# A change to a kernel

A Trainium2 kernel in Tile. Each change is traced through the code before it is run; then its result is given, and at the end why.

## The inputs

From the reference program:

~~~python
kernel_name = 'mk_adj_seq_d2_adj_512_3ed22e'
def setup_inputs(seed: int = 0):
    np.random.seed(seed)
    _w = jnp.asarray
    def _rec_inputs():
        import jax
        import jax.numpy as jnp
        _gk = jax.random.key(seed)
        x = 7.22e-05 + 1 * jax.random.normal(jax.random.fold_in(_gk, 1), (64, 256, 512), jnp.float32)
        _a = jax.random.bernoulli(jax.random.fold_in(_gk, 2), 0.03125, (64, 256, 256))
        _a = jnp.logical_or(_a, jnp.swapaxes(_a, -1, -2))
        _a = jnp.logical_or(_a, jnp.eye(256, dtype=bool))
        _af = _a.astype(jnp.float32)
        adj = _af
        return x, adj
    x, adj = _rec_inputs()
    def _L0_gnn_setup():
        import jax, jax.numpy as jnp
        import numpy as np
        BS, N, H = (8, 2048, 512)
        NEG_INF = -1000000000.0
        LEAKY_SLOPE = 0.01
        key = jax.random.key(seed)
        ks = jax.random.split(key, 8)
        feats = jax.random.normal(ks[0], (BS, N, H), dtype=jnp.float32)
        adj = jax.random.randint(ks[1], (BS, N, N), 0, 2).astype(jnp.float32)
        adj = jnp.maximum(adj, jnp.eye(N, dtype=jnp.float32)[None])
        s = 1.0 / np.sqrt(H)
        return {'feats': feats, 'adj_mat': adj, 'fc_w': jax.random.normal(ks[2], (H, H), dtype=jnp.float32) * s, 'fc_b': jax.random.normal(ks[3], (H,), dtype=jnp.float32) * s, 'q_w': jax.random.normal(ks[4], (1, H), dtype=jnp.float32) * s, 'q_b': jax.random.normal(ks[5], (1,), dtype=jnp.float32) * s, 'k_w': jax.random.normal(ks[6], (1, H), dtype=jnp.float32) * s, 'k_b': jax.random.normal(ks[7], (1,), dtype=jnp.float32) * s}
    _L0_gnn_all = _L0_gnn_setup()
    _L0_gnn_in = {k: v for k, v in _L0_gnn_all.items() if k in ('fc_w', 'fc_b', 'q_w', 'q_b', 'k_w', 'k_b', )}
    del _L0_gnn_all
    def _L1_gnn_setup():
        import jax, jax.numpy as jnp
        import numpy as np
        NUM_HEADS = 8
        EPS = 1e-09
        key = jax.random.key(seed)
        ks = jax.random.split(key, 8)
        B, N, D = (2, 2048, 512)
        s = 1.0 / np.sqrt(D)
        x = jax.random.normal(ks[0], (B, N, D), dtype=jnp.float32)
        adjacency = jax.random.uniform(ks[1], (B, N, N), dtype=jnp.float32)
        W_q = jax.random.normal(ks[2], (D, D), dtype=jnp.float32) * s
        W_k = jax.random.normal(ks[3], (D, D), dtype=jnp.float32) * s
        W_v = jax.random.normal(ks[4], (D, D), dtype=jnp.float32) * s
        b_q = jnp.zeros((D,), jnp.float32)
        b_k = jnp.zeros((D,), jnp.float32)
        b_v = jnp.zeros((D,), jnp.float32)
        w_g = jax.random.normal(ks[5], (2 * D,), dtype=jnp.float32) * (1.0 / np.sqrt(2 * D))
        b_g = jnp.zeros((), jnp.float32)
        return {'x': x, 'adjacency': adjacency, 'W_q': W_q, 'b_q': b_q, 'W_k': W_k, 'b_k': b_k, 'W_v': W_v, 'b_v': b_v, 'w_g': w_g, 'b_g': b_g}
    _L1_gnn_all = _L1_gnn_setup()
    _L1_gnn_in = {k: v for k, v in _L1_gnn_all.items() if k in ('W_q', 'b_q', 'W_k', 'b_k', 'W_v', 'b_v', 'w_g', 'b_g', )}
    del _L1_gnn_all
    return {
        "x": x,
        "adj": adj,
        "L0_gnn_fc_w": _L0_gnn_in["fc_w"],
        "L0_gnn_fc_b": _L0_gnn_in["fc_b"],
        "L0_gnn_q_w": _L0_gnn_in["q_w"],
        "L0_gnn_q_b": _L0_gnn_in["q_b"],
        "L0_gnn_k_w": _L0_gnn_in["k_w"],
        "L0_gnn_k_b": _L0_gnn_in["k_b"],
        "L1_gnn_W_q": _L1_gnn_in["W_q"],
        "L1_gnn_b_q": _L1_gnn_in["b_q"],
        "L1_gnn_W_k": _L1_gnn_in["W_k"],
        "L1_gnn_b_k": _L1_gnn_in["b_k"],
        "L1_gnn_W_v": _L1_gnn_in["W_v"],
        "L1_gnn_b_v": _L1_gnn_in["b_v"],
        "L1_gnn_w_g": _L1_gnn_in["w_g"],
        "L1_gnn_b_g": _L1_gnn_in["b_g"],
    }
~~~

## The kernel

This version passes the check below. Parts that the changes do not touch are left out, as marked.

~~~python
from contextlib import ExitStack
import concourse.bass as bass
import concourse.tile as tile
from concourse import act_sets
from concourse import mybir
from concourse.bass import ts
from concourse.masks import make_identity
from concourse._compat import with_exitstack
F32 = mybir.dt.float32
I32 = mybir.dt.int32
AF = mybir.ActivationFunctionType
ALU = mybir.AluOpType
AX = mybir.AxisListType
ENGINES = {getattr(mybir.EngineType, e) for e in ("PE", "DVE", "Activation", "Pool", "SP")}
P = 128
LOWEST = -3.4028234663852886e38
R_LOW, R_HIGH = 1e-20, 1e25
@with_exitstack
def kernel_body(
    ctx: ExitStack,
    tc: tile.TileContext,
    x: bass.AP,
# ... lines 23 to 38 left out
):
    nc = tc.nc
    NB, N, D = x.shape
    NH = 8
    HD = D // NH
    B = 32
    RS = P // 4
    NC = D // P
    TPG = N // P
    GP = 2
    T = GP * TPG
    TOK = GP * N
    NG = NB // GP
    SCALE = 1.0 / HD**0.5
    HALF = D // 2
# ... lines 54 to 56 left out
    const = ctx.enter_context(tc.tile_pool(name="const", bufs=1))
# ... lines 58 to 63 left out
    ident = const.tile([P, P], F32, tag="ident", name="ident")
    make_identity(nc, ident)
    eps = const.tile([P, 1], F32, tag="eps", name="eps")
    nc.gpsimd.memset(eps, 1e-9)
    minus = const.tile([P, 1], F32, tag="minus", name="minus")
    nc.gpsimd.memset(minus, -1.0)
    def column(src, tag, pool=const, q=nc.sync):
        t = pool.tile([P, NC], F32, tag=tag, name=tag)
        q.dma_start(t, src.rearrange("(c p) -> p c", p=P))
        return t
    def row(src, tag, pool=const):
        n = src.shape[0]
        t = pool.tile([P, n], F32, tag=tag, name=tag)
        nc.sync.dma_start(t, src.unsqueeze(0).to_broadcast([P, n]))
        return t
    def weights(src, tag, pool):
        t = pool.tile([P, NC, D], F32, tag=tag, name=tag)
        nc.sync.dma_start(t, src.rearrange("(c p) d -> p c d", p=P))
        return t
    def transposed_weights(w, pool, psum, copy):
        t = pool.tile([P, NC, D], F32, tag="fcT", name="fcT")
        for hc in range(NC):
            pt = psum.tile([P, 512], F32, tag="bank", name=f"pfc_{hc}")
            for oc in range(NC):
                nc.tensor.transpose(pt[:, ts(oc, P)], w[:, oc, ts(hc, P)], ident)
            copy(t[:, hc, :], pt)
        return t
    wk_row = const.tile([P, D], F32, tag="wk_row", name="wk_row")
    wq_row = const.tile([P, D], F32, tag="wq_row", name="wq_row")
    kqc = const.tile([P, 1], F32, tag="kqc", name="kqc")
    NR = 4
    recip0 = const.tile([P, NG, T], F32, tag="recip0", name="recip0")
    recip1 = const.tile([P, NR, GP, NC, N // B], F32, tag="recip1", name="recip1")
    def fast():
        main = ExitStack()
        with main:
            one = main.enter_context(tc.tile_pool(name="one", bufs=1))
            wts = main.enter_context(tc.tile_pool(name="wts", bufs=1))
            two = main.enter_context(tc.tile_pool(name="two", bufs=2))
            four = main.enter_context(tc.tile_pool(name="four", bufs=4))
            six = main.enter_context(tc.tile_pool(name="six", bufs=6))
            ps = main.enter_context(
                tc.tile_pool(name="ps", bufs=4, space=bass.MemoryType.PSUM)
            )
            psc = main.enter_context(
                tc.tile_pool(name="psc", bufs=2, space=bass.MemoryType.PSUM)
            )
            def bank(name):
                return ps.tile([P, 512], F32, tag="bank", name=name)
            def pair(name):
                return psc.tile([P, 2, 512], F32, tag="pair", name=name)
            dram = main.enter_context(
                tc.tile_pool(name="dram", bufs=2, space=bass.MemoryType.DRAM)
            )
            drams = main.enter_context(
                tc.tile_pool(name="drams", bufs=4, space=bass.MemoryType.DRAM)
            )
            def load_adj(g):
                a_sb = one.tile([P, TPG, GP * N // B, B], F32, tag="adj", name=f"adj_{g}")
                src = af[ts(g, TOK), :].rearrange(
                    "(b r) (j q c) -> q r j b c", r=B, q=P // B, c=B
                )
                for q in range(P // B):
                    nc.sync.dma_start(a_sb[q * B : (q + 1) * B], src[q])
                return a_sb
            def load_x(g):
                x_sb = one.tile([P, T, D], F32, tag="x", name=f"x_{g}")
                nc.sync.dma_start(x_sb, xf[ts(g, TOK), :].rearrange("(t p) d -> p t d", p=P))
                return x_sb
            ones = const.tile([P, 2, RS], F32, tag="ones", name="ones")
# ... lines 134 to 136 left out
            every = const.tile([P, P], F32, tag="every", name="every")
# ... lines 138 to 141 left out
            fc_nat = one.tile([P, T, D], F32, tag="xT", name="fc_nat")
            for c in range(NC):
                nc.scalar.dma_start(fc_nat[:, c, :], fc_w[ts(c, P), :])
            def rows_of_chunks(vectors, name, tag):
                t = one.tile([NC * len(vectors), P], F32, tag=tag, name=name)
                for n, v in enumerate(vectors):
                    nc.sync.dma_start(t[n * NC : (n + 1) * NC, :], v.rearrange("(c p) -> c p", p=P))
                return t
# ... lines 150 to 155 left out
            cols_0 = const.tile([P, 3 * NC], F32, tag="cols_0", name="cols_0")
            cols_1 = const.tile([P, 2 * NC], F32, tag="cols_1", name="cols_1")
            qw_col, kw_col, fcb_col = (cols_0[:, ts(n, NC)] for n in range(3))
            bq_col, bv_col = (cols_1[:, ts(n, NC)] for n in range(2))
            def columns(rows, cols, name):
                n = rows.shape[0]
                pt = bank(name)
                nc.tensor.transpose(pt[:, 0:n], rows, ident[0:n, 0:n])
                nc.vector.tensor_copy(cols, pt[:, 0:n])
# ... lines 165 to 168 left out
            def rows_of_x():
                pr = bank("rows_qk")[0:2, :]
                for oc in range(NC):
                    nc.tensor.matmul(
                        pr, lhsT=cols_0[:, oc : oc + NC + 1 : NC], rhs=fc_nat[:, oc, :],
                        start=(oc == 0), stop=(oc == NC - 1),
                    )
                rows = one.tile([2, D], F32, tag="junk", name="rows_qk_sb")
                nc.scalar.copy(rows, pr)
                return rows
            def spread_rows(rows):
                for n, dst in enumerate((wq_row, wk_row)):
                    pt = bank(f"row_{n}")
                    nc.tensor.matmul(
                        pt, lhsT=ident[0:2, n : n + 1].to_broadcast([2, P]), rhs=rows,
                        start=True, stop=True,
                    )
                    nc.scalar.copy(dst, pt)
            def constant():
                both = two.tile([P, NC], F32, tag="c", name="qk_col")
                part = two.tile([P, 2, T], F32, tag="kq", name="qk_fcb")
# ... lines 190 to 200 left out
            def constants_of_projections():
# ... lines 202 to 210 left out
                rows = two.tile([P, HALF], F32, tag="xt", name="pc_rows")
                nc.scalar.copy(rows, pc)
                def add():
                    pt = bank("pct")
                    for m in range(2):
                        nc.tensor.transpose(pt[:, ts(m, P)], rows[:, ts(m, P)], ident)
                    cols = pt[:, 0 : 2 * P].rearrange("p (m n r) -> p n m r", m=2, r=RS)
                    for n, col in enumerate((bq_col, bq_col, bv_col, bv_col)):
                        half = col[:, ts(n % 2, 2)]
                        nc.vector.tensor_tensor(half, half, cols[:, n, :, 0], ALU.add)
                    nc.vector.tensor_tensor(bv_col, bv_col, fcb_col, ALU.add)
                return add
            def block(w, r, c):
                return w[:, 2 * r : 2 * r + 2, c * HALF : (c + 1) * HALF]
            def blocks_of_weights(w, name):
                a11, a12, a21, a22 = (block(w, f, o) for o, f in ((0, 0), (0, 1), (1, 0), (1, 1)))
                s = wts.tile([P, 3, 2, HALF], F32, tag=f"{name}_s", name=f"{name}_s")
                a_w[name] = {1: a11, 2: a12, 3: s[:, 2], 4: a22, 5: a21, 6: s[:, 0], 7: s[:, 1]}
                return [
                    lambda: nc.vector.tensor_tensor(s[:, 1], a11, a21, ALU.subtract),
                    lambda: nc.vector.tensor_tensor(a21, a21, a22, ALU.add),
                    lambda: nc.vector.tensor_tensor(s[:, 0], a21, a11, ALU.subtract),
                    lambda: nc.vector.tensor_tensor(s[:, 2], a12, s[:, 0], ALU.subtract),
                ]
            def blocks_of_tokens(xT, name):
                b11, b12, b21, b22 = (block(xT, f, k) for f, k in ((0, 0), (0, 1), (1, 0), (1, 1)))
                s = one.tile([P, 4, 2, N], F32, tag="tb", name=name)
                sums = ((b12, b11), (b22, s[:, 0]), (b22, b12), (b21, s[:, 1]))
                def issue(n):
                    nc.vector.tensor_tensor(s[:, n], *sums[n], ALU.subtract)
                return {1: b11, 2: b21, 3: b22, 4: s[:, 3], 5: s[:, 0], 6: s[:, 1], 7: s[:, 2]}, issue
            def blocks_of_x1(xp, name):
                def by_pieces(b):
                    return b.rearrange("p (a n m) -> p a n m", a=P // B, m=B)
                def by_chunks(b):
                    return b.rearrange("p (t c n) -> p c t n", t=TPG, c=2)
                def place(b):
                    return b.rearrange("p (n a m) -> p a n m", a=P // B, m=B)
                b11, b12, b21, b22 = (xp[:, f, k] for f, k in ((0, 0), (0, 1), (1, 0), (1, 1)))
                s = one.tile([P, 4, TPG * HALF], F32, tag="tb", name=name)
# ... lines 251 to 253 left out
                xc = one.tile([P, 3, TPG * HALF], F32, tag="xT", name=f"{name}_c")
                def issue(n):
                    nc.vector.tensor_tensor(t[n], *sums[n], ALU.subtract)
                def copy(n):
                    nc.scalar.copy(place(xc[:, n]), (given[0], given[2], given[3])[n])
                def moving(b):
                    return b.rearrange("p (a t c m) -> p c t a m", a=P // B, t=TPG, m=B)
# ... lines 261 to 265 left out
            class Product:
                scores = False
                def __init__(self, name, a, b, out, rows, bias=None):
                    self.name, self.a, self.b, self.out = name, a, b, out
                    self.rows, self.bias = rows, bias
# ... lines 271 to 285 left out
                def fresh(self, n, scores=False):
                    name = f"{self.name}_{n}"
                    dst = (pair(name)[:, 0] if scores else bank(name)).rearrange(
                        "p (m k) -> p m k", m=2
                    )
                    self.add(n, dst, True)
                    return dst
                def read(self, dst, src, o):
                    if self.bias is None:
                        nc.scalar.copy(dst, src)
                        return
                    for m in range(2):
                        nc.scalar.activation(
                            dst[:, m], src[:, m], AF.Identity,
                            bias=self.bias[:, 2 * o + m : 2 * o + m + 1],
                        )
                def keep(self, src, o, n):
                    s = four.tile([P, 2, HALF], F32, tag="s", name=f"{self.name}_s{n}")
                    self.read(s, src, o)
                    return s
                def sum(self, o, k, src, s):
                    nc.vector.tensor_tensor(self.out(o, k), src, s, ALU.add)
                def p1(self):
                    self.r = self.fresh(1)
                def keep_1(self):
                    self.s1 = self.keep(self.r, 0, 1)
                def p2(self):
                    self.r1 = self.fresh(2)
                def sum_00(self):
                    self.sum(0, 0, self.r1, self.s1)
                def p6(self):
                    self.add(6, self.r, False)
                    self.s2 = self.keep(self.r, 1, 2)
                def p7(self):
                    self.r2 = self.fresh(7, self.scores)
                def p5(self):
                    self.add(5, self.r, False)
                    self.s4 = self.keep(self.r, 1, 4)
                def sum_11(self):
                    self.sum(1, 1, self.r2, self.s4)
                def p3(self):
                    self.add(3, self.r, False)
                    self.read(self.out(0, 1), self.r, 0)
                def p4(self):
                    self.add(4, self.r2, False)
                def sum_10(self):
                    self.sum(1, 0, self.r2, self.s2)
            class Mixed(Product):
                def __init__(self, name, a, b, out, r):
                    super().__init__(name, a, b, out, True)
                    self.recip = r
                def keep(self, src, o, n):
                    k = n // 4
                    s = four.tile([P, 2, HALF], F32, tag="s", name=f"{self.name}_s{n}")
                    for m in range(2):
                        nc.scalar.mul(s[:, m], src[:, m], self.recip[:, TPG * k + m : TPG * k + m + 1])
                    nc.gpsimd.tensor_tensor(s, s, self.out(o, k), ALU.add)
                    return s
                def sum(self, o, k, src, s):
                    dst = self.out(o, k)
                    for m in range(2):
                        nc.vector.scalar_tensor_tensor(
                            dst[:, m], src[:, m], self.recip[:, TPG * k + m : TPG * k + m + 1],
                            s[:, m], ALU.mult, ALU.add,
                        )
                def p3(self):
                    self.add(3, self.r, False)
                def sum_01(self):
                    self.sum(0, 1, self.r, self.out(0, 1))
            def dot_rows(src, w_row, init, dst, name):
                junk = one.tile([P, D], F32, tag="junk", name=name)
                nc.vector.tensor_tensor_reduce(
                    out=junk, in0=src, in1=w_row, scale=1.0, scalar=init,
                    op0=ALU.mult, op1=ALU.add, accum_out=dst,
                )
            v_all = one.tile([P, T, D], F32, tag="v", name="v")
            class Group:
                def __init__(self, g):
                    self.g = g
                    self.kq = two.tile([P, 2, T], F32, tag="kq", name=f"kq_{g}")
                def load_adj(self):
                    self.a = load_adj(self.g)
                def load_x(self):
                    self.x = load_x(self.g)
                def dot_k(self, t):
                    dot_rows(
                        self.x[:, t, :], wk_row, kqc, self.kq[:, 0, t : t + 1], f"jk_{self.g}_{t}"
                    )
                def dot_q(self, t):
                    dot_rows(
                        self.x[:, t, :], wq_row, 0.0, self.kq[:, 1, t : t + 1], f"jq_{self.g}_{t}"
                    )
                def adjt(self, mask=False):
                    g = self.g
                    self.am = two.tile([P, TPG, GP, N], F32, tag="am", name=f"am_{g}")
                    self.e0 = one.tile([P, TPG, GP, N], F32, tag="e0", name=f"e0_{g}")
                    flat = "p j g i -> p (j g i)"
                    am, e0 = self.am.rearrange(flat), self.e0.rearrange(flat)
                    nc.vector.transpose(am, self.a.rearrange("p j b c -> p (j b c)"))
                    if mask:
                        nc.vector.tensor_scalar(e0, am, 1.0, 1e9, ALU.subtract, ALU.mult)
                def mask(self):
                    flat = "p j g i -> p (j g i)"
                    am, e0 = self.am.rearrange(flat), self.e0.rearrange(flat)
                    nc.scalar.activation(e0, am, AF.Identity, bias=minus)
                    nc.scalar.mul(e0, e0, 1e9)
                def add_eps(self):
                    am = self.am.rearrange("p j g i -> p (j g i)")
                    nc.scalar.activation(am, am, AF.Identity, bias=eps)
                def queries(self):
                    pt = bank(f"qrow_{self.g}")
                    for t in range(T):
                        nc.tensor.transpose(
                            pt[:, ts(t, P)], self.kq[:, 1, t : t + 1].to_broadcast([P, P]),
                            ident,
                        )
                    self.qrow = one.tile([P, P, T], F32, tag="qrow", name=f"qrow_{self.g}")
                    nc.scalar.copy(self.qrow.rearrange("p n t -> p t n"), pt.rearrange("p (t n) -> p t n", t=T))
                def spread(self):
                    q = dram.tile([TOK], F32, tag="q", name=f"q_{self.g}")
                    nc.sync.dma_start(q.rearrange("(p t) -> p t", p=P), self.kq[:, 1, :])
                    self.qrow = one.tile([P, P, T], F32, tag="qrow", name=f"qrow_{self.g}")
                    nc.sync.dma_start(
                        self.qrow.rearrange("p n t -> p (n t)"),
                        q.unsqueeze(0).to_broadcast([P, TOK]),
                    )
                def weights(self, jc):
                    e = self.e0[:, jc].rearrange("p g i -> p (g i)")
                    for gr in range(GP):
                        t = gr * TPG + jc
                        eg = self.e0[:, jc, gr].rearrange("p (t n) -> p t n", t=TPG)
                        nc.vector.scalar_tensor_tensor(
                            eg, self.qrow[:, :, ts(gr, TPG)].rearrange("p n t -> p t n"),
                            self.kq[:, 0, t : t + 1], eg, ALU.add, ALU.add,
                        )
                    nc.vector.scalar_tensor_tensor(e, e, 0.01, e, ALU.mult, ALU.max)
                    nc.scalar.activation(e, e, AF.Exp)
                def add_tiles(self):
                    self.es0 = two.tile([P, TOK], F32, tag="xt", name=f"es0_{self.g}")
                    e0, es0 = self.e0, self.es0.rearrange("p (g i) -> p g i", g=GP)
                    nc.vector.tensor_tensor(es0, e0[:, 0], e0[:, 1], ALU.add)
                def parts_0(self):
                    turned = two.tile([P, TOK], F32, tag="xt", name=f"es0t_{self.g}")
                    self.part0 = one.tile([P, TOK // B], F32, tag="part0", name=f"part0_{self.g}")
                    nc.vector.transpose(turned, self.es0)
                    nc.vector.tensor_reduce(
                        self.part0, turned.rearrange("p (m c) -> p m c", c=B), AX.X, ALU.add
                    )
                def recip(self):
                    pt = bank(f"rc_{self.g}")[:, 0 : TOK // B]
                    nc.tensor.matmul(pt, lhsT=every, rhs=self.part0, start=True, stop=True)
                    tot = one.tile([P, T], F32, tag="tot0", name=f"tot0_{self.g}")
                    for q in range(P // B):
                        rows = slice(q * B, (q + 1) * B)
                        nc.scalar.copy(
                            tot[rows, :], pt[rows, :].rearrange("p (t q) -> p q t", q=P // B)[:, q]
                        )
                    nc.vector.reciprocal(recip0[:, self.g, :], tot)
                def sums(self):
                    sm = bank(f"sm0_{self.g}")[:, 0:P]
                    for jc in range(TPG):
                        for t in range(T):
                            gr, ic = divmod(t, TPG)
                            nc.tensor.matmul(
                                sm[ts(t, RS), :], lhsT=ones[:, 0, :], rhs=self.e0[:, jc, gr, ts(ic, P)],
                                start=(jc == 0), stop=(jc == TPG - 1), tile_position=(0, t * RS),
                            )
                    self.sms = one.tile([P, P], F32, tag="sms", name=f"sms_{self.g}")
                    nc.scalar.copy(self.sms, sm)
                def recip_of_sums(self):
                    pt = bank(f"rc_{self.g}")[:, 0:P]
                    nc.tensor.transpose(pt, self.sms, ident)
                    nc.vector.reciprocal(
                        recip0[:, self.g, :], pt.rearrange("p (t r) -> p t r", t=T)[:, :, 0]
                    )
                def mix(self, c):
                    g = self.g
                    if c == 0:
                        def of_tokens(src):
                            return lambda o, k: src[
                                :, TPG * k : TPG * (k + 1), o * HALF : (o + 1) * HALF
                            ]
                        self.yT = one.tile([P, NC, TOK], F32, tag="xT", name=f"yT_{g}")
                        b, self.ysum = blocks_of_tokens(self.yT, f"tb_{g}")
                        self.pf = Mixed(
                            f"pf_{g}", "fc", b, of_tokens(self.x), recip0[:, g, :]
                        )
                    y = bank(f"y_{g}_{c}")
                    for gr in range(GP):
                        for j in range(TPG):
                            nc.tensor.matmul(
                                y[:, ts(gr, N)], lhsT=self.x[:, gr * TPG + j, ts(c, P)],
                                rhs=self.e0[:, j, gr, :],
                                start=(gr == 0 and j == 0), stop=(gr == GP - 1 and j == TPG - 1),
                                skip_group_check=True,
                            )
                    nc.scalar.copy(self.yT[:, c, :], y)
                def features_first(self):
                    g = self.g
                    xT = one.tile([P, NC, TOK], F32, tag="qT", name=f"xT_{g}")
# ... lines 486 to 498 left out
                    def product(t):
                        pp = bank(f"fp_{g}_{t}")
                        for c in range(NC):
                            nc.tensor.matmul(
                                pp, lhsT=xT[:, c, ts(t, P)], rhs=fcT[:, c, :],
                                start=(c == 0), stop=(c == NC - 1),
                            )
                        nc.scalar.copy(fp[:, t, :], pp)
# ... lines 507 to 545 left out
                def begin(self):
                    g = self.g
                    def to(dst):
                        return lambda o, k: block(dst, o, k)
                    def to_v(o, k):
                        return self.v[:, TPG * k : TPG * (k + 1), o * HALF : (o + 1) * HALF]
                    self.d = {}
                    self.x1T = one.tile([P, 2, GP, TPG * HALF], F32, tag="x1T", name=f"x1T_{g}")
                    self.c = two.tile([P, T], F32, tag="c", name=f"c_{g}")
                    self.qT = one.tile([P, NC, TOK], F32, tag="qT", name=f"qT_{g}")
                    self.kT = one.tile([P, NC, TOK], F32, tag="kT", name=f"kT_{g}")
# ... lines 557 to 562 left out
                def send(self, o, k):
                    x1 = self.x[:, TPG * k : TPG * (k + 1), o * HALF : (o + 1) * HALF]
                    xt = two.tile([P, TPG * HALF], F32, tag="xt", name=f"xt_{self.g}_{o}{k}")
                    nc.vector.transpose(
                        xt.rearrange("p (q n m) -> p n q m", q=P // B, m=B), x1
                    )
                    d = drams.tile([P, TPG * HALF], F32, tag="x1", name=f"xd_{self.g}_{o}{k}")
                    nc.sync.dma_start(d, xt)
                    self.d[o, k] = d
                def fetch_by_act(self, o, k):
                    self.fetch(o, k, nc.scalar)
                def fetch_by_both(self, o, k):
                    self.fetch(o, k, two_queues=True)
                def fetch(self, o, k, queue=nc.sync, two_queues=False):
                    src = self.d[o, k].rearrange("(a r) (q n) -> q r a n", r=B, q=P // B)
                    dst = self.x1T[:, o, k].rearrange("(q r) (a n) -> q r a n", r=B, a=P // B)
                    for q in range(P // B):
                        (nc.scalar if two_queues and q % 2 else queue).dma_start(dst[q], src[q])
                def x1t(self, t):
                    pt = bank(f"x1Tp_{self.g}_{t}")
                    for c in range(NC):
                        nc.tensor.transpose(pt[:, ts(c, P)], self.x[:, t, ts(c, P)], ident)
                    for f in range(2):
                        x1T = self.x1T[:, f, t // TPG].rearrange(
                            "p (a t c m) -> p t c a m", a=P // B, t=TPG, m=B
                        )
                        nc.scalar.copy(
                            x1T[:, t % TPG],
                            pt[:, ts(f, HALF)].rearrange("p (c a m) -> p c a m", c=2, m=B),
                        )
                def keys(self, t):
                    dot_rows(
                        self.x[:, t, :], wgc_row, 0.0, self.c[:, t : t + 1], f"jc_{self.g}_{t}"
                    )
                def residual(self, gr):
                    self.xv = one.tile([P, NC, N], F32, tag="oTs", name=f"xv_{self.g}_{gr}")
                    for c in range(NC):
                        nc.scalar.activation(
                            self.xv[:, c].rearrange("p (t a m) -> p t a m", t=TPG, m=B),
                            self.x1T[:, c // 2, gr].rearrange(
                                "p (a t c m) -> p c t a m", a=P // B, t=TPG, m=B
                            )[:, c % 2],
                            AF.Identity,
                            bias=bv_col[:, c : c + 1],
                        )
                def turn_residual(self, gr):
                    if gr == 0:
                        self.xb = {}
                    self.xb[gr] = two.tile([P, NC * N], F32, tag="xb", name=f"xb_{self.g}_{gr}")
                    nc.vector.transpose(self.xb[gr], self.xv.rearrange("p c i -> p (c i)"))
                def scores(self, u):
# ... lines 614 to 616 left out
                    for jc in range(TPG):
                        t = gr * TPG + jc
                        sc = pair(f"sc_{g}_{u}_{jc}").rearrange("p a (b i) -> p a b i", b=2)
                        for pr in range(2):
                            for par in range(2):
                                rows = slice(par * HD, (par + 1) * HD)
                                nc.tensor.matmul(
                                    sc[:, par, pr, :],
                                    lhsT=self.kT[rows, 2 * hg + pr, ts(t, P)],
                                    rhs=self.qT[rows, 2 * hg + pr, ts(gr, N)],
                                    start=True,
                                    stop=True,
                                )
                        if g == NG - 1 and u == 3:
                            if jc == 0:
                                last = one.tile([P, 2, 2, 2, N], F32, tag="x", name="e_last")
                            e = last[:, jc]
                        else:
                            e = six.tile([P, 2, 2, N], F32, tag="e", name=f"e_{g}_{u}_{jc}")
                        nc.scalar.activation(e, sc, AF.Exp, bias=self.c[:, t : t + 1], scale=SCALE)
                        self.e[u, jc] = e
                def factor(self, u, jc):
                    ef = self.e[u, jc].rearrange("p a b i -> p (a b) i")
                    nc.vector.tensor_tensor(
                        ef, ef,
                        self.am[:, jc, u // 2, :].unsqueeze(1).to_broadcast([P, 4, N]), ALU.mult,
                    )
                def both(self, u):
                    self.esum[u] = two.tile([P, 2, 2, N], F32, tag="es", name=f"es_{self.g}_{u}")
                    nc.vector.tensor_tensor(self.esum[u], self.e[u, 0], self.e[u, 1], ALU.add)
                def attend(self, gr):
                    g = self.g
                    self.oTs[gr] = one.tile([P, 2, 512], F32, tag="oTs", name=f"oTs_{g}_{gr}")
                    for hg in range(2):
                        po = bank(f"oT_{g}_{gr}_{hg}")
                        oT = po.rearrange("p (r i) -> p r i", r=2)
                        for pr in range(2):
                            for jc in range(TPG):
                                for par in range(2):
                                    h = 4 * hg + 2 * pr + par
                                    nc.tensor.matmul(
                                        oT[par * HD : (par + 1) * HD, pr, :],
                                        lhsT=self.v[:, gr * TPG + jc, ts(h, HD)],
                                        rhs=self.e[2 * gr + hg, jc][:, par, pr, :],
                                        start=(jc == 0),
                                        stop=(jc == TPG - 1),
                                    )
                        nc.scalar.copy(self.oTs[gr][:, hg, :], po)
                def parts(self, u):
                    g, (gr, hg), nb = self.g, divmod(u, 2), NC * N // B
                    if hg == 0:
                        self.part = two.tile([P, 2, nb], F32, tag="part", name=f"part_{g}_{gr}")
                    pool, tag = ((two, "osb"), (one, "e0"), (one, "e0"), (one, "adj"))[u]
                    turned = pool.tile([P, NC * N], F32, tag=tag, name=f"est_{g}_{u}")
                    nc.vector.transpose(turned, self.esum[u].rearrange("p a b i -> p (a b i)"))
                    nc.vector.tensor_reduce(
                        self.part[:, hg, :], turned.rearrange("p (m c) -> p m c", c=B),
                        AX.X, ALU.add,
                    )
                def totals(self, gr, dst):
                    half = NC * N // B // 2
                    for par in range(2):
                        nc.tensor.matmul(
                            dst[par * HD : (par + 1) * HD, :].rearrange("p (a m) -> p a m", a=2),
                            lhsT=every[:, 0:HD], rhs=self.part[:, :, par * half : (par + 1) * half],
                            start=True, stop=True, skip_group_check=True,
                        )
                    self.tot = dst
                def totals_1(self):
                    self.totals(1, bank(f"tot_{self.g}_1")[:, 0 : NC * N // B])
                def totals_0(self):
                    self.totals(0, bank(f"tot_{self.g}_0")[:, 0 : NC * N // B])
                def ratios(self, gr):
                    self.rs = recip1[:, self.g % NR, gr]
                    nc.vector.reciprocal(self.rs.rearrange("p m b -> p (m b)"), self.tot)
                def sums_1(self, gr):
                    g = self.g
                    sm = bank(f"sm_{g}_{gr}")[:, 0:N]
                    for hg in range(2):
                        for n in range(4):
                            nc.tensor.matmul(
                                sm[ts(n, RS), :], lhsT=ones[:, hg, :],
                                rhs=self.esum[2 * gr + hg][:, n // 2, n % 2, :],
                                start=(hg == 0), stop=(hg == 1), tile_position=(0, n * RS),
                                skip_group_check=True,
                            )
                    self.sms1[gr] = two.tile([P, N], F32, tag="xt", name=f"sms1_{g}_{gr}")
                    nc.scalar.copy(self.sms1[gr], sm)
                def sums_of_e(self, gr):
                    g = self.g
                    sm = bank(f"sm_{g}_{gr}")[:, 0:N]
                    for hg in range(2):
                        for jc in range(TPG):
                            for n in range(4):
                                nc.tensor.matmul(
                                    sm[ts(n, RS), :], lhsT=ones[:, hg, :],
                                    rhs=self.e[2 * gr + hg, jc][:, n // 2, n % 2, :],
                                    start=(hg == 0 and jc == 0), stop=(hg == 1 and jc == TPG - 1),
                                    tile_position=(0, n * RS), skip_group_check=True,
                                )
                    self.sms1[gr] = two.tile([P, N], F32, tag="xt", name=f"sms1_{g}_{gr}")
                    nc.scalar.copy(self.sms1[gr], sm)
                def turn(self, gr):
                    g = self.g
                    self.osb[gr] = two.tile([P, NC * N], F32, tag="osb", name=f"osb_{g}_{gr}")
                    nc.vector.transpose(self.osb[gr], self.oTs[gr].rearrange("p a i -> p (a i)"))
                def ratios_r(self, gr):
                    g, nb = self.g, N // B
                    rc = two.tile([P, 2, nb], F32, tag="rc", name=f"rc_{g}_{gr}")
                    nc.vector.reciprocal(rc, self.st.rearrange("p (b c) -> p c b", c=B)[:, 0:2, :])
                    rs = recip1[:, g % NR, gr].rearrange("p (h n) b -> p h n b", h=2)
                    nc.vector.tensor_copy(rs, rc.unsqueeze(2).to_broadcast([P, 2, 2, nb]))
                    for q in range(4):
                        m = q ^ 1
                        nc.vector.tensor_copy(
                            rs[q * B : (q + 1) * B, :, m % 2, :], rc[m * B : (m + 1) * B]
                        )
                    self.rs = recip1[:, g % NR, gr]
                def divide(self, gr):
                    nb, rs = N // B, self.rs
                    blocks = self.osb[gr].rearrange("p (m c) -> p m c", c=B)
                    nc.vector.tensor_tensor(
                        blocks, blocks,
                        rs.rearrange("p m b -> p (m b)").unsqueeze(2).to_broadcast(
                            [P, NC * nb, B]
                        ), ALU.mult,
                    )
                def complete(self, gr):
                    nc.vector.tensor_tensor(self.osb[gr], self.osb[gr], self.xb[gr], ALU.add)
                def ratios_t(self, gr):
                    self.st = one.tile([P, N], F32, tag="sms1", name=f"st_{self.g}_{gr}")
                    nc.vector.transpose(self.st, self.sms1[gr])
                def finish(self, gr):
                    g, nb = self.g, N // B
                    self.osb[gr] = two.tile([P, NC * N], F32, tag="osb", name=f"osb_{g}_{gr}")
                    for hg in range(2):
# ... lines 753 to 755 left out
                        nc.vector.tensor_tensor(
                            blocks, blocks,
                            self.rs[:, ts(hg, 2)].rearrange("p n b -> p (n b)").unsqueeze(2).to_broadcast(
                                [P, 2 * nb, B]
                            ), ALU.mult,
                        )
                        nc.vector.tensor_tensor(o, o, self.xb[gr][:, ts(hg, 512)], ALU.add)
                    self.store(gr, 2 * (nc.sync, nc.scalar) if gr else 4 * (nc.sync,))
                def store(self, gr, queues=4 * (nc.sync,)):
                    dst = of[ts(self.g * GP + gr, N), :].rearrange(
                        "(b r) (n q c) -> q r n b c", r=B, q=P // B, c=B
                    )
                    src = self.osb[gr].rearrange("p (n b c) -> p n b c", n=NC, c=B)
                    for q in range(P // B):
                        queues[q].dma_start(dst[q], src[q * B : (q + 1) * B])
            def in_range(lo, hi, name):
                n0, n1 = (hi - lo) * T, (hi - lo) * GP * NC * N // B
                ok = one.tile([P, n0 + n1], F32, tag="junk", name=f"ok_{name}")
                for src, a, b in ((recip0[:, lo:hi].rearrange("p g t -> p (g t)"), 0, n0),
                                  (recip1[:, lo % NR : lo % NR + hi - lo].rearrange(
                                      "p g a h b -> p (g a h b)"), n0, n0 + n1)):
                    nc.vector.tensor_scalar(ok[:, a:b], src, R_LOW, None, ALU.is_ge)
                    nc.vector.scalar_tensor_tensor(
                        ok[:, a:b], src, R_HIGH, ok[:, a:b], ALU.is_le, ALU.mult
                    )
                okp = const.tile([P, 1], F32, tag=f"okp_{name}", name=f"okp_{name}")
                nc.vector.tensor_reduce(okp, ok, AX.X, ALU.min)
                if "all" in checked:
                    nc.vector.tensor_tensor(okp, okp, checked["all"], ALU.min)
                checked["all"] = okp
            def attention_and_layer_0(D, A, F, X, check):
                A("scores:0")
                D("attend:1 totals_1")
                F("add_tiles")
                A("scores:1 factor:0:0 factor:0:1 pv.sum_11 pv.p3 pv.p4")
                D("ratios:1 turn:1")
                F("parts_0")
                A("factor:1:0 factor:1:1 pv.sum_10 both:0 both:1")
                check()
                F("mix:0 mix:1 ysum:0 recip")
                D("divide:1 complete:1 store:1")
                A("residual:1")
                F("mix:2 mix:3 ysum:1 ysum:2 ysum:3")
                A("parts:0")
                F("pf.p1 pf.keep_1 pf.p2 pf.p6 pf.sum_00 begin send:0:0 fetch:0:0")
                A("turn_residual:1 parts:1")
                F("pf.p7 pf.p5")
                A("scores:2 attend:0 totals_0")
                F("pf.sum_11 send:1:1 fetch:1:1")
                A("factor:2:0 factor:2:1 turn:0")
                F("pf.p3 pf.sum_01 send:0:1 pq.p1 pq.keep_1 copy:0 fetch_by_both:0:1")
                A("ratios:0 both:2")
                F("pf.p4 pf.sum_10 send:1:0")
                A("scores:3")
                F("fetch:1:0")
                A("factor:3:0")
                F("pk.p1 pk.keep_1 pv.p1 pv.keep_1")
            def check_ranges():
                in_range(NG - NR // 2, NG, "last")
                pk = bank("pok")
                nc.tensor.transpose(pk[0:1, 0:P], checked["all"], ident)
                def flag_ready():
                    oks = one.tile([1, 2], F32, tag="oks", name="oks")
                    nc.vector.tensor_reduce(oks[:, 0:1], pk[0:1, 0:P], AX.X, ALU.min)
                    nc.vector.tensor_copy(flag, oks[:, 0:1])
                return flag_ready
            checked = {}
            def step(d, a, f, n, check):
                def of(group):
                    def issue(pieces):
                        for piece in pieces.split():
                            name, *args = piece.split(":")
                            if group is None:
                                continue
                            target = group
                            if "." in name:
                                part, name = name.split(".")
                                target = getattr(group, part)
                            getattr(target, name)(*map(int, args))
                    return issue
                D, A, F, X = of(d), of(a), of(f), of(n)
                X("load_adj")
                if a is not None:
                    attention_and_layer_0(D, A, F, X, check)
                else:
                    f.features_first()
                    F("pq.p1 pq.keep_1 copy:0 pk.p1 pk.keep_1 pv.p1 pv.keep_1")
                F("xsum:0 xsum:1 xsum:2 pq.p6 keys:2 keys:3 keys:0 keys:1")
                X("load_x")
                A("factor:3:1 both:3")
                F("pq.p7 pq.p2 pq.sum_00 xsum:3 pq.p5 pk.p6 pq.sum_11 pq.p3")
                A("divide:0")
                X("dot_q:0 dot_q:1 dot_q:2 dot_q:3 spread")
                F("pq.p4 pq.sum_10 copy:1 copy:2")
                A("complete:0 store:0 parts:2")
                if n is None:
                    A("parts:3")
                F("pk.p7 pk.p5 pk.sum_11 residual:0")
# ... lines 854 to 858 left out
                F("turn_residual:0")
                if n is None:
                    A("attend:1 totals_1 ratios:1 turn:1 divide:1 complete:1 store:1")
                    F("residual:1 turn_residual:1")
                    F("pv.p2 scores:0 pv.p6 pv.sum_00 factor:0:0 factor:0:1 scores:1 both:0 pv.p7")
                    F("factor:1:0 factor:1:1 both:1 scores:2 pv.p5 sums_1:0 scores:3 pv.sum_11")
                    F("ratios_t:0 ratios_r:0 factor:2:0 factor:2:1 pv.p3 pv.p4 factor:3:0 pv.sum_10")
                    F("factor:3:1 attend:0 finish:0 sums_of_e:1 attend:1")
                    F("ratios_t:1 ratios_r:1 finish:1")
                    check_ranges()()
# ... lines 869 to 888 left out
                    def check():
                        if d is not None and (d.g % NR == NR - 1 or d.g == NG - NR // 2 - 1):
                            in_range(d.g // NR * NR, d.g + 1, f"{d.g}")
                    step(d, a, f, n, check)
                    d, a, f = a, f, n
    def general(pool):
# ... lines 895 to 904 left out
        with tc.tile_pool(name="gwps", bufs=2, space=bass.MemoryType.PSUM) as wps:
            fcT = transposed_weights(fc_nat, pool, wps, nc.vector.tensor_copy)
        with tc.For_i(0, NG, 1) as g, ExitStack() as stack:
            one = stack.enter_context(tc.tile_pool(name="gone", bufs=1))
            ps = stack.enter_context(
                tc.tile_pool(name="gps", bufs=4, space=bass.MemoryType.PSUM)
            )
            def bank(name):
                return ps.tile([P, 512], F32, tag="gbank", name=name)
            def tile_of(shape, name):
                return one.tile([P, *shape], F32, tag=name, name=name)
# ... lines 916 to 920 left out
            def transposed(src, name):
                dst = tile_of([NC, TOK], name)
                for c in range(NC):
                    pt = bank(f"{name}p{c}")
                    for t in range(T):
                        nc.tensor.transpose(pt[:, ts(t, P)], src[:, t, ts(c, P)], ident)
                    nc.vector.tensor_copy(dst[:, c, :], pt)
                return dst
            def product(dst, lhsT, rhs):
                for c in range(NC):
                    nc.tensor.matmul(
                        dst, lhsT=lhsT(c), rhs=rhs(c), start=(c == 0), stop=(c == NC - 1)
                    )
            def dots(src, w_row, init, name):
                dst = tile_of([T], name)
                for t in range(T):
                    junk = tile_of([D], "gjunk")
                    nc.vector.tensor_tensor_reduce(
                        out=junk, in0=src[:, t, :], in1=w_row, scale=1.0, scalar=init,
                        op0=ALU.mult, op1=ALU.add, accum_out=dst[:, t : t + 1],
                    )
                return dst
            def as_row(col, name):
                pt = bank(f"{name}p")
                for t in range(T):
                    nc.tensor.transpose(
                        pt[:, ts(t, P)], col[:, t : t + 1].to_broadcast([P, P]), ident
                    )
                dst = tile_of([TOK], name)
                nc.vector.tensor_copy(dst, pt)
                return dst
            def softmax(e, sums):
                mx = tile_of([1], "gmx")
                nc.vector.tensor_reduce(mx, e, AX.X, ALU.max, negate=True)
                nc.scalar.activation(e, e, AF.Exp, bias=mx, accum_out=sums)
# ... lines 956 to 1051 left out
    flag = const.tile([1, 1], I32, tag="flag", name="flag")
# ... lines 1053 to 1055 left out
    with tc.If(fine == 0):
        with tc.tile_pool(name="gw", bufs=1) as pool:
            general(pool)
_INS = [
# ... lines 1060 to 1064 left out
_OUTS = [((64, 256, 512), "float32")]
def kernel(**inputs):
# ... lines 1067 to 1073 left out
    for name in _INS:
# ... lines 1075 to 1078 left out
        args.append(nc.dram_tensor(f"in_{name}_dram", a.shape, _mybir.dt.from_np(a.dtype), kind="ExternalInput").ap())
    for i, (shape, dtype) in enumerate(_OUTS):
        dt = _mybir.dt.from_np(_np.dtype(dtype))
        args.append(nc.dram_tensor(f"out_{i}_dram", shape, dt, kind="ExternalOutput").ap())
# ... lines 1083 to 1088 left out
~~~

## The check

Each version is built for the chip and then run in the instruction-level simulator with its race detector on. The run must end, and the outputs must be finite and agree with the reference within bounds. A version can fail by a data race, a semaphore race, a deadlock, NaN or inf, wrong values, a read of memory that it has not written, or a refusal by the build. The simulator fills memory that was never written with NaN and refuses most reads of bytes that still belong to an earlier tile. Tile gives a tile its slot at its first write; tiles of one tag take their slots in the order in which the code first writes them, while other ready work may be reordered; a deadlock over slots is found when the kernel is built.

## Change 1, to the kernel above

~~~diff
--- before.py
+++ after.py
@@ -359,7 +359,9 @@
                     op0=ALU.mult, op1=ALU.add, accum_out=dst,
                 )
             v_all = one.tile([P, T, D], F32, tag="v", name="v")
+            ALL = 2 * NC * N // B + TOK // B
             class Group:
+                older = None
                 def __init__(self, g):
                     self.g = g
                     self.kq = two.tile([P, 2, T], F32, tag="kq", name=f"kq_{g}")
@@ -426,14 +428,27 @@
                     nc.vector.tensor_tensor(es0, e0[:, 0], e0[:, 1], ALU.add)
                 def parts_0(self):
                     turned = two.tile([P, TOK], F32, tag="xt", name=f"es0t_{self.g}")
-                    self.part0 = one.tile([P, TOK // B], F32, tag="part0", name=f"part0_{self.g}")
+                    if self.older is None:
+                        self.parts_all = two.tile(
+                            [P, ALL], F32, tag="part", name=f"part0_{self.g}"
+                        )
+                    else:
+                        self.parts_all = self.older.part_all
                     nc.vector.transpose(turned, self.es0)
                     nc.vector.tensor_reduce(
-                        self.part0, turned.rearrange("p (m c) -> p m c", c=B), AX.X, ALU.add
+                        self.parts_all[:, ALL - TOK // B : ALL], turned.rearrange("p (m c) -> p m c", c=B), AX.X, ALU.add
                     )
                 def recip(self):
-                    pt = bank(f"rc_{self.g}")[:, 0 : TOK // B]
-                    nc.tensor.matmul(pt, lhsT=every, rhs=self.part0, start=True, stop=True)
+                    lo = ALL - TOK // B
+                    first = lo if self.older is None else 0
+                    all_sums = bank(f"rc_{self.g}")[:, 0:ALL]
+                    nc.tensor.matmul(
+                        all_sums[:, first:ALL], lhsT=every, rhs=self.parts_all[:, first:ALL],
+                        start=True, stop=True,
+                    )
+                    if self.older is not None:
+                        self.older.all_sums = all_sums[:, 0:lo]
+                    pt = all_sums[:, lo:ALL]
                     tot = one.tile([P, T], F32, tag="tot0", name=f"tot0_{self.g}")
                     for q in range(P // B):
                         rows = slice(q * B, (q + 1) * B)
@@ -665,7 +680,8 @@
                 def parts(self, u):
                     g, (gr, hg), nb = self.g, divmod(u, 2), NC * N // B
                     if hg == 0:
-                        self.part = two.tile([P, 2, nb], F32, tag="part", name=f"part_{g}_{gr}")
+                        self.part_all = two.tile([P, ALL], F32, tag="part", name=f"part_{g}_{gr}")
+                        self.part = self.part_all[:, 0 : 2 * nb].rearrange("p (a m) -> p a m", a=2)
                     pool, tag = ((two, "osb"), (one, "e0"), (one, "e0"), (one, "adj"))[u]
                     turned = pool.tile([P, NC * N], F32, tag=tag, name=f"est_{g}_{u}")
                     nc.vector.transpose(turned, self.esum[u].rearrange("p a b i -> p (a b i)"))
@@ -689,6 +705,14 @@
                 def ratios(self, gr):
                     self.rs = recip1[:, self.g % NR, gr]
                     nc.vector.reciprocal(self.rs.rearrange("p m b -> p (m b)"), self.tot)
+                def ratios_of_all(self):
+                    self.rs = recip1[:, self.g % NR, 1]
+                    sums = self.all_sums.rearrange("p (a b m) -> p b a m", a=2, b=2)
+                    for par in range(2):
+                        rows = slice(par * HD, (par + 1) * HD)
+                        nc.vector.reciprocal(
+                            self.rs[rows].rearrange("p (a n) b -> p a (n b)", a=2), sums[rows, par]
+                        )
                 def sums_1(self, gr):
                     g = self.g
                     sm = bank(f"sm_{g}_{gr}")[:, 0:N]
@@ -785,15 +809,15 @@
                 checked["all"] = okp
             def attention_and_layer_0(D, A, F, X, check):
                 A("scores:0")
-                D("attend:1 totals_1")
+                D("attend:1")
                 F("add_tiles")
                 A("scores:1 factor:0:0 factor:0:1 pv.sum_11 pv.p3 pv.p4")
-                D("ratios:1 turn:1")
+                D("turn:1")
                 F("parts_0")
                 A("factor:1:0 factor:1:1 pv.sum_10 both:0 both:1")
+                F("mix:0 mix:1 ysum:0 recip")
+                D("ratios_of_all divide:1 complete:1 store:1")
                 check()
-                F("mix:0 mix:1 ysum:0 recip")
-                D("divide:1 complete:1 store:1")
                 A("residual:1")
                 F("mix:2 mix:3 ysum:1 ysum:2 ysum:3")
                 A("parts:0")
@@ -834,6 +858,7 @@
                             getattr(target, name)(*map(int, args))
                     return issue
                 D, A, F, X = of(d), of(a), of(f), of(n)
+                f.older = d
                 X("load_adj")
                 if a is not None:
                     attention_and_layer_0(D, A, F, X, check)
~~~

### Trace

1. The hunks, in order.
   - `ALL = 2 * NC * N // B + TOK // B`, and `older = None` on Group.
   - `parts_0`: the tile of tag "part0" (pool `one`) goes. Its sums go to columns ALL-16..ALL of a "part" tile (pool `two`), either a fresh one or `self.older.part_all`.
   - `recip`: one matmul into one bank covers columns `first:ALL`, and the first part is stored as `older.all_sums`.
   - `parts`: the "part" tile becomes [P, ALL], and `self.part` is a view of its first 2*nb columns.
   - New `ratios_of_all`, two reciprocals out of PSUM into `recip1`.
   - `attention_and_layer_0`: D loses `totals_1` and `ratios:1`, gains `ratios_of_all` after `recip`, and `check()` moves after both.
   - `step`: `f.older = d`.

2. Sizes. NC=4, N=256, B=32, TOK=512, so nb=32 and ALL=64+16=80. `lo`=64. `part_all[:, 0 : 2 * nb]` is 0:64, viewed as [P,2,32]. The new sums lie at 64:80, 16 columns, and `turned.rearrange("p (m c) -> p m c", c=B)` reduces to [P,16]. The shapes agree and the two column ranges are disjoint.

3. Who are d, a and f? The rotation `d, a, f = a, f, n` gives d=f-2 and a=f-1. The first step has d=a=None and f=0, the second d=None, a=0, f=1, the third d=0, a=1, f=2. The last has d=29, a=30, f=31, n=None. `f.older = d` is set before any piece of f in that step, so f=0 and f=1 have None and the others have d. D pieces are skipped when `group is None`, so `all_sums` is never looked up on a missing group.

4. Is `d.part_all` the tile of gr 1, and fully written, when `recip` reads 0:80? In `parts`, u=2 (hg 0) makes a new tile and u=3 writes `self.part[:, 1, :]` of the same tile. The earlier code ran `D("attend:1 totals_1")` right at the beginning of the following step and read both halves, so `parts:2` and `parts:3` of that group lie in the step before. `parts:2` is printed there. The usual `parts:3` is in left-out lines, but the removed `totals_1` bounds its place and the diff does not touch it. Columns 64:80 come from f's `parts_0`, issued before `recip`. All 80 columns are written before the matmul.

5. With older None, `first = lo`, so only 64:80 are read from the fresh tile, the columns that `parts_0` just wrote. `pt = all_sums[:, lo:ALL]` reads only those in PSUM. Nothing unwritten is touched.

6. Slots of "part", bufs=2. Step f=1: tile 1 from `parts_0`, tile 2 from `A("parts:0")`, tile 3 from `parts:2`. Tile 3 needs tile 1's slot, whose last reader is `recip`, issued well earlier. Tile 2 is last read by `totals_0`. Step f=2: `parts_0` writes into tile 3, `recip` reads it, then `parts:0` makes tile 4 in tile 2's slot. `parts:2` makes tile 5 in tile 3's slot, after `recip`. A middle step g repeats this: the old gr 1 tile ends at `recip`, the gr 0 tile at `totals_0`. Last step: a=30 makes its two tiles and then uses `totals_1 ratios:1`, both methods kept. No cycle: the reader that frees a slot never sits behind the writer that wants it.

7. Does the late write into an older tile risk a stale handle? The tile's accessors include `parts_0` and `recip`, and no third "part" tile comes between d's `parts:2` and this `recip`, since `parts:0` of a follows at `A("parts:0")`. The slot still belongs to it.

8. Does one matmul with the full `every` equal the two removed ones with `every[:, 0:HD]`? The lines filling `every` are left out, so its form must follow from use. In `parts_0`, the block transpose leaves partial sums for token m*32+r at partition q*32+r, and in `recip` `tot[rows]` takes each quarter's rows from `pt[rows]`. For this to be the softmax total, output row p must sum partitions equal to p mod 32, for all 128 columns. Hence columns 64..127 repeat columns 0..63, and the sum for rows 64..127 matches the old `dst[par * HD : ...]` result.

9. Index order. Old: row half par, column (a,m) took `self.part[:, a, par*16 + m]`. New: column a*32+par*16+m of `all_sums`, and `"p (a b m) -> p b a m", a=2, b=2` with index par gives [64,2,16] at exactly those columns. The destination `self.rs[rows]` is [64,4,8], and `"p (a n) b -> p a (n b)"` gives [64,2,16], flat index a*16+n*8+b. The old `ratios` wrote flat (m b) from (a m), the same order. Values agree.

10. Legality. The matmul output is 80 fp32 columns, 320 bytes inside a 2 KiB bank, with `start=True`; the operands are SBUF fp32. The reciprocals run on VectorE with one PSUM input, partitions 0..63 and 64..127 in and out, fp32. The Trainium skill's PSUM page lets VectorE read PSUM at element-aligned addresses; this holds.

11. The bank now has ScalarE readers (`tot` copies) and VectorE readers (`ratios_of_all`). The PSUM page warns that even two reads of one bank and quadrant by different engines collide. Both go through one tile, and Tile serializes same-bank pairs of two engines within a tensor. The tile's release waits for both readers too. The removed `tot_` bank lowers the demand on the four "bank" slots. The last reader follows `recip` directly in code order, and its VectorE predecessors (`ysum:0`, the `recip0` reciprocal) need yT and `tot`, and `ysum:0` also the "tb" slot, whose earlier users are issued before it. No hold on a bank closes a loop.

12. Order of `self.rs`. `ratios_of_all` sets d's rs to gr 1 before `divide:1`, and `divide:1` previously also stood after `recip`. `turn:1` still precedes it, and the "osb" order (turn:1, parts:0, turn:0) is unchanged.

13. `check()` moved. For d.g%4==3 it reads `recip1` of d's slot, gr 1, now written by `ratios_of_all`, just before. The slot that a (a.g%4==0) will overwrite is written by `A("ratios:0 both:2")`, later still. `recip0` is read up to d.g, while f writes d.g+2. "junk" has 272 of 512 columns. At d.g=29 the same holds. The range check still sees the right values.

14. Space: "part" grows from 256 to 320 bytes in two slots (+128), "part0" loses 64; net about +64 bytes per partition. A total of the printed tags (one about 75 KB, wts assumed 57 KB with weights left out, two 38 KB, four 8 KB, six 25 KB, const about 9 KB) comes close to the roughly 208 KiB usable. Left-out tiles keep the total from being formed in bytes. The growth is one small line, so a refusal is possible but not shown.

15. Left-out lines: `features_first` and part of `step` could call `parts_0` or `recip`; both handle `older` None. Nothing printed still names `part0` as an attribute.

16. Weighing: no fault was met. The riskiest new access is f's `recip` reading columns 0:64 of d's "part" tile, closed by `self.parts_all = self.older.part_all` with no new "part" tile before `A("parts:0")`. The residue is the small SBUF growth in a nearly full memory. The version is expected to pass.

Verdict before the run: it passes the check (chance of passing: 85 in 100).

### Result

The version passed the check. It also gave the right result on a Trainium2 chip.

## Why change 1 passed

A near version read memory that it had not written, or went out of bounds:

~~~text
RuntimeError: Attempt to read data for sbuf tensor recip1_72 (id: 13) accessed memory that's partially uninitialized
~~~

From that version to this one:

~~~diff
--- before.py
+++ after.py
@@ -816,7 +816,7 @@
                 F("parts_0")
                 A("factor:1:0 factor:1:1 pv.sum_10 both:0 both:1")
-                check()
                 F("mix:0 mix:1 ysum:0 recip")
                 D("ratios_of_all divide:1 complete:1 store:1")
+                check()
                 A("residual:1")
                 F("mix:2 mix:3 ysum:1 ysum:2 ysum:3")
~~~

The easiest place to break was the order of `check()` against `ratios_of_all`. `in_range` reads whole groups of `recip1`: `recip1[:, lo % NR : lo % NR + hi - lo]`. `check` first acts at `d.g` = 3, with lo 0 and hi 4, so all four slots are read, both `gr` halves. Slot 3, half 1, is d's own.

Before the change `ratios:1` filled that half early, ahead of `check()`. Now `ratios_of_all` fills it (`self.rs = recip1[:, self.g % NR, 1]`), and it cannot run until `recip` has put d's totals in `all_sums`. So `check()` had to move behind `D("ratios_of_all divide:1 complete:1 store:1")`, and the diff moves it.

The near version leaves `check()` ahead of `F("mix:0 mix:1 ysum:0 recip")`. Tile orders a read only against writes already traced, so the range check there reads slot 3, half 1, with no writer. The message says `recip1_72` is "partially uninitialized", which fits: the other halves were written. The message names no instruction, but `check()` is the only line that differs between the two versions, so the reader is its `in_range` call, and the call at `d.g` = 3 is the first that acts. At later checks the half would hold an older group's ratios (not run).

The rule, that never-written bytes may as a rule not be read, comes from the check and the message.

The trace in hindsight. The forecast was right. Step 13 decided it: "gr 1, now written by `ratios_of_all`, just before", and its 272 columns recount as 16 + 256. The weighing nevertheless named the shared "part" tile as the riskiest access, while the near run shows the place of `check()` to be at least as sharp. Step 4 (where `parts:3` stands), step 6 (first tile in step f=1, with `features_first` unseen), step 8 (the content of `every`) and step 14 (the weights' size) rested on left-out lines. The pass settles the space doubt, a slot deadlock at build, and the values from the shared matmul within the bounds. The correct chip run is a separate observation.

To carry over. When a change delays the write of a slice of a shared tile, find every reader of the whole tile in issue order, conditional range checks included, and test the first trip on which that slice has never been written.
